# A change to a kernel

A Trainium2 kernel in raw Bass. Each change is traced through the code before it is run; then its result is given, and at the end why.

## The inputs

From the reference program:

~~~python
kernel_name = 'mk_adaln_ffn_d4_seqx_r8_c55d27'
~~~

The reference program's inputs, by name, type and shape:

~~~text
x: float32 [64, 32, 512]
itok_B_3_7: int32 [64]
itok_B_2_6: int32 [64]
itok_Bx16_0_63: int32 [64, 16]
itok_B_207_1644: int32 [64]
itok_B_0_30: int32 [64]
L0_cond_weight: float32 [8, 512, 512]
L0_ffn_gate_w: float32 [512, 8]
L0_ffn_up_w: float32 [512, 1024]
L0_ffn_down_w: float32 [1024, 512]
L0_ffn_fc1_w: float32 [512, 256]
L0_ffn_fc2_w: float32 [256, 512]
L0_ffn_expert_w: float32 [256, 256]
L0_ffn_ln_gamma: float32 [512]
L0_ffn_ln_beta: float32 [512]
L1_cond_W_gate: float32 [1376, 512]
L1_cond_W_up: float32 [1376, 512]
L1_cond_W_down: float32 [512, 1376]
L1_cond_A_gate: float32 [1, 16, 16, 512]
L1_cond_B_gate: float32 [1, 16, 1376, 16]
L1_cond_A_up: float32 [1, 16, 16, 512]
L1_cond_B_up: float32 [1, 16, 1376, 16]
L1_cond_A_down: float32 [1, 16, 16, 1376]
L1_cond_B_down: float32 [1, 16, 512, 16]
L1_ffn_W_base: float32 [512, 512]
L1_ffn_b_base: float32 [512]
L1_ffn_W_gate: float32 [8, 512]
L1_ffn_W_thr: float32 [1, 512]
L1_ffn_b_thr: float32 [1]
L1_ffn_A: float32 [8, 16, 512]
L1_ffn_B: float32 [8, 512, 16]
L2_cond_Wq: float32 [4096, 512]
L2_cond_Wk: float32 [1024, 512]
L2_cond_Wv: float32 [1024, 512]
L2_cond_Wo: float32 [512, 4096]
L2_cond_q_norm_w: float32 [128]
L2_cond_k_norm_w: float32 [128]
L2_cond_k_cache: float32 [64, 32, 8, 128]
L2_cond_v_cache: float32 [64, 32, 8, 128]
L2_ffn_W_base: float32 [512, 512]
L2_ffn_b_base: float32 [512]
L2_ffn_W_router: float32 [8, 512]
L2_ffn_A: float32 [8, 16, 512]
L2_ffn_B: float32 [8, 512, 16]
L3_cond_weights: float32 [32, 32, 32]
L3_ffn_W: float32 [512, 512]
L3_ffn_bias: float32 [512]
L3_ffn_A: float32 [16, 16, 512]
L3_ffn_Bf: float32 [16, 512, 16]
L3_ffn_coeffs: float32 [16]
L3_ffn_scales: float32 [16]
~~~

## The kernel

This version passes the check below. Parts that the changes do not touch are left out, as marked.

~~~python
from contextlib import ExitStack
import numpy as np
import concourse.bass as bass
from concourse import mybir
F32 = mybir.dt.float32
F32R = mybir.dt.float32r
I32 = mybir.dt.int32
U32 = mybir.dt.uint32
ALU = mybir.AluOpType
ACT = mybir.ActivationFunctionType
AX = mybir.AxisListType.X
P = 128
NT = 16
NB = 64
D = 512
FT = 11
SCALE = 1.0 / float(np.sqrt(128))
S_ = slice(None)
class Stage:
    def __init__(self, nc, name):
        self.nc, self.name = nc, name
        self.mem, self.marks = ExitStack(), ExitStack()
        self.sems = []
    def sb(self, name, shape, dt=F32):
        return self.mem.enter_context(self.nc.sbuf_tensor(f"{self.name}_{name}", shape, dt))
    def ps(self, name, shape):
        return self.mem.enter_context(self.nc.psum_tensor(f"{self.name}_{name}", shape, F32))
    def pair(self, name, shape):
        return self.sb(name + "H", shape, F32R), self.sb(name + "L", shape, F32R)
    def sem(self, name):
# ... lines 31 to 47 stand in the diff
    def sem(self, k):
        return self.sems[k % self.n]
    def at(self, k, part=None):
        return 16 * (self.each * (k // self.n) + (part or self.each))
    def landed(self, k, part=None):
        return self.sem(k), self.at(k, part)
class Chain:
    def __init__(self, sem):
        self.sem, self.n = sem, 0
# ... lines 57 to 61 left out
class Weights:
    def __init__(self, st, n, cols, tiles, name="stage"):
        self.tiles = tiles
        self.raw = st.slots(name, n, [P, cols])
        self.hi, self.lo_v, self.lo_g = st.sem(name + "_hi"), st.sem(name + "_lov"), st.sem(name + "_log")
# ... lines 67 to 69 left out
    def view(self, k):
        h = self.tiles[k][0]
        kn, n = h.shape[1], h.shape[2]
# ... lines 73 to 84 left out
    def fetch(self, sp, k):
        if k >= self.raw.n:
            self.ready(sp, k - self.raw.n)
        sp.dma_start(self.view(k), self.tiles[k][2]).then_inc(self.raw.sem(k), 16)
    def high(self, act, k):
        act.wait_ge(self.raw.sem(k), self.raw.at(k))
        act.activation(self.tiles[k][0], self.view(k), ACT.Copy).then_inc(self.hi, 1)
    def low(self, e, k):
        h, l, _ = self.tiles[k]
        e.wait_ge(self.hi, k + 1)
        e.tensor_tensor(l, self.view(k), h.bitcast(F32), ALU.subtract).then_inc(self.lo_g if self.by_pool(k) else self.lo_v, 1)
class Front:
    def __init__(self, st, src, ident, ahead, dst, sems=None):
        self.src, self.ident, self.dst = src, ident, dst
        self.nat = st.slots("nat", ahead, [P, D], sems=sems)
        self.ps = [st.ps(f"frontp{i}", [P, 4, P]) for i in range(2)]
        self.turned, self.hi, self.lo = st.sem("turned"), st.sem("front_hi"), st.sem("front_lo")
    def fetch(self, sp, t):
        if t >= self.nat.n:
            sp.wait_ge(self.turned, t - self.nat.n + 1)
        sp.dma_start(self.nat[t][:, :], self.src[t * P:(t + 1) * P, :]).then_inc(self.nat.sem(t), 16)
    def gather(self, pool, t, rows):
        if t >= self.nat.n:
            pool.wait_ge(self.turned, t - self.nat.n + 1)
        pool.indirect_dma_start(self.nat[t][:, :], None, self.src,
                                bass.IndirectOffsetOnAxis(ap=rows[:, t:t + 1], axis=0)).then_inc(self.nat.sem(t), 16)
# ... lines 111 to 117 left out
    def high(self, act, t):
        act.wait_ge(self.turned, t + 1)
        act.activation(self.dst(t)[0], self.ps[t % 2][:, :, :], ACT.Copy).then_inc(self.hi, 1)
    def low(self, dve, t):
        h, l = self.dst(t)
        dve.wait_ge(self.hi, t + 1)
        dve.tensor_tensor(l, self.ps[t % 2][:, :, :], h.bitcast(F32), ALU.subtract).then_inc(self.lo, 1)
def sl(pair, *at):
    return pair[0][at], pair[1][at]
def mm3(pe, out, ks, start=True, stop=True):
    n = 3 * len(ks)
    for m, ((ah, al), (bh, bl)) in enumerate(ks):
        for z, (a, b) in enumerate(((ah, bh), (ah, bl), (al, bh))):
            i = pe.matmul(out, a, b, start=start and m + z == 0, stop=stop and 3 * m + z == n - 1)
    return i
def low_part(e, pair, src):
    return e.tensor_tensor(pair[1], src, pair[0].bitcast(F32), ALU.subtract)
# ... lines 135 to 138 left out
def l0_cond(nc, A, S):
    st = Stage(nc, "l0c")
# ... lines 141 to 163 left out
    x_hi, x_lo, mm, copied = st.sem("x_hi"), st.sem("x_lo"), st.sem("mm"), st.sem("copied")
# ... lines 165 to 169 left out
    with nc.Block() as block:
# ... lines 171 to 190 left out
        def _(act):
            r = [act.alloc_register(f"actlane{m}") for m in range(8)]
            def high(s):
                if s >= NG:
                    return
                if s >= NX:
                    act.wait_ge(mm, s - NX + 1)
                if s % 2 == 0:
                    act.reg_load(r[0:min(8, NL - 4 * s)], src[0:1, 4 * s:min(4 * s + 8, NL)])
                for j in range(4):
                    v = act.snap(r[4 * (s % 2) + j], min_val=0, max_val=NB - 1)
                    act.activation(lane(xm[s % NX][0], j), xs[:, :, bass.ds(v * 32, 32)], ACT.Copy).then_inc(x_hi, 1)
# ... lines 203 to 221 left out
            def low(s):
                if s >= NG:
                    return
                if s % 2 == 0:
                    dve.reg_load(r[0:min(8, NL - 4 * s)], src[0:1, 4 * s:min(4 * s + 8, NL)])
                for j in range(4):
                    v = dve.snap(r[4 * (s % 2) + j], min_val=0, max_val=NB - 1)
                    h, l = (lane(z, j) for z in xm[s % NX])
                    dve.wait_ge(x_hi, 4 * s + j + 1)
                    dve.tensor_tensor(l, xs[:, :, bass.ds(v * 32, 32)], h.bitcast(F32), ALU.subtract).then_inc(x_lo, 1)
# ... lines 232 to 273 left out
        def _(pe):
# ... lines 275 to 285 left out
            def group(s, k, passes, first=False, last=False):
                at = own[s % 8] + k * 8 * D
# ... lines 288 to 316 left out
def l0_ffn(nc, A, S, before):
    st = Stage(nc, "l0f")
# ... lines 319 to 329 left out
    half = st.sb("eps", [P, 2])
# ... lines 331 to 370 left out
    def bank(cb, i):
        return pw[(24 * cb + i) % 6]
# ... lines 373 to 567 left out
def l1_up(nc, A, S, before):
    st = Stage(nc, "l1u")
    ident, _ = S["ident"]
    C, NC = 256, 8
# ... lines 572 to 578 left out
    xT = [st.pair(f"xT{i}", [P, 4, C]) for i in range(2)]
# ... lines 580 to 593 left out
    before_x = S["x1_stores"]
# ... lines 595 to 602 left out
    def bank(*key):
        return pw[use[key] % 6][:, 0:C]
    def bank_free(pe, *key):
        u = use[key] - 6
        if u >= 0:
            kind, c, i = used[u]
# ... lines 609 to 791 left out
def l1_down(nc, A, S, before):
    st = Stage(nc, "l1d")
    C = 256
# ... lines 795 to 821 left out
    def bank(cb, i):
        return pw[(6 * cb + i) % 8]
# ... lines 824 to 830 left out
    with nc.Block() as block:
# ... lines 832 to 834 left out
            def fetch(cb, ks):
                for k in ks:
                    i = FT * cb + k
                    if i >= 4:
                        a_ready(sp, i - 4)
                    sp.dma_start(raw[i][:, :], S["act"][k * P:(k + 1) * P, cb * D:(cb + 1) * D]).then_inc(raw.sem(i), 16)
# ... lines 841 to 875 left out
            def low(cb, ks):
                for k in ks:
                    if k % 2:
                        i = FT * cb + k
                        pool.wait_ge(a_hi, i + 1)
                        low_part(pool, sl(ap[i % NA], S_, S_), raw[i][:, :]).then_inc(a_lo_g, 1)
# ... lines 882 to 890 left out
        def _(act):
            def high(cb, ks):
                for k in ks:
                    i = FT * cb + k
                    act.wait_ge(*raw.landed(i))
                    if i >= NA:
                        act.wait_ge(a_used, i - NA + 1)
                    act.activation(ap[i % NA][0][:, :], raw[i][:, :], ACT.Copy).then_inc(a_hi, 1)
# ... lines 899 to 925 left out
            def low(cb, ks):
                for k in ks:
                    if k % 2 == 0:
                        i = FT * cb + k
                        dve.wait_ge(a_hi, i + 1)
                        low_part(dve, sl(ap[i % NA], S_, S_), raw[i][:, :]).then_inc(a_lo_v, 1)
# ... lines 932 to 1010 left out
class Rope:
    def __init__(self, st, A, S):
        self.A = A
        self.posi, self.posi_in = st.const("posi", [P, NT], I32)
        self.pcol, self.pcol_in = st.const("pcol", [P, 1])
        self.invf, self.invf_in = st.const("invf", [P, 64])
        self.ws = {n: st.const(f"w{n}", [P, P]) for n in ("q", "k")}
        self.pos = st.sb("pos", [P, NT])
        self.fr, self.kk = st.sb("fr", [P, NT, 64]), st.sb("kk", [P, NT, 64])
        self.angle, self.sines, self.made_v, self.made_g = (st.sem(n) for n in ("angle", "sines", "rope_v", "rope_g"))
        self.tabs = S["rope"]
        S["rope_made"] = self.made_v, self.made_g
    def fetch(self, sp):
        sp.dma_start(self.posi[:, :], self.A["seqcol"]).then_inc(self.posi_in, 16)
        sp.dma_start(self.pcol[:, :], self.A["pcol"]).then_inc(self.pcol_in, 16)
        sp.dma_start(self.invf[:, :], self.A["invf"]).then_inc(self.invf_in, 16)
        for n in ("q", "k"):
            w, w_in = self.ws[n]
            sp.dma_start(w[:, :], row_bc(self.A[f"{n}norm"], P)).then_inc(w_in, 16)
    def weights(self, n, lo):
        half = slice(0, 64) if lo else slice(64, P)
        return self.ws[n][0][:, half].unsqueeze(1).broadcast_to([P, NT, 64])
    def on_vector(self, dve):
# ... lines 1034 to 1064 left out
        dve.tensor_scalar(kk, kk, -1.0, float(np.pi / 2), ALU.mult, ALU.add).then_inc(angle, 1)
# ... lines 1066 to 1081 left out
        if tt in (8, 9):
# ... lines 1083 to 1088 left out
class Blocks:
    def __init__(self, st, A, S):
        self.A = A
        self.bd = S["bd"]
        self.wg, self.wg_in = S["wg"]
        self.jm, self.jm_in = st.const("jm", [P, 4])
        self.wx = st.sb("wx", [P, NT, 4, 32])
        self.masked, self.hi, self.lo = st.sem("wx_masked"), st.sem("bd_hi"), st.sem("bd_lo")
        S["bd_made"] = self.lo
    def fetch(self, sp):
        sp.dma_start(self.jm[:, :], self.A["jmask"]).then_inc(self.jm_in, 16)
    def on_vector(self, dve):
        dve.wait_ge(self.wg_in, 16 * NB)
        dve.wait_ge(self.jm_in, 16)
        for m in range(4):
# ... lines 1104 to 1108 left out
            low_part(dve, sl(self.bd, S_, gs, S_, S_), self.wx[:, gs, :, :]).then_inc(self.lo, 1)
            yield
    def on_scalar(self, act, tt):
        if 2 <= tt < 6:
            m = tt - 2
            gs = slice(4 * m, 4 * m + 4)
            act.wait_ge(self.masked, 4 * m + 4)
            act.activation(self.bd[0][:, gs, :, :], self.wx[:, gs, :, :], ACT.Copy).then_inc(self.hi, 1)
    def on_pool(self, pool, tt):
        pass
def moe(nc, A, S, before, kind, Beside):
    st = Stage(nc, f"moe{kind}")
    beside = Beside(st, A, S)
# ... lines 1122 to 1131 stand in the diff
    po = [st.ps(f"po{i}", [P, D]) for i in range(2)]
    sm = [st.sb(f"sm{i}", [P, 64]) for i in range(4)]
# ... lines 1134 to 1136 left out
    xr = st.slots("xr", 6, [P, D], each=2)
    w = Weights(st, 2, 2048, [(*sl(gc, S_, S_, S_), rows_of(A[f"gc{kind}"], 0, 4)),
                              (*sl(base, S_, S_, S_), rows_of(A[f"base{kind}"], 0, 4)),
                              (*sl(bt, S_, S_, S_), A[f"bt{kind}"].unsqueeze(1))])
    bias, bias_in = st.const("bias", [P, D])
# ... lines 1142 to 1151 left out
    with nc.Block() as block:
        @block.sync
        def _(sp):
            def fetch(tt):
                if tt < NT:
                    if tt >= 6:
                        sp.wait_ge(d_lo, tt - 5)
                    sp.dma_start(dr[tt][:, :, :], rows_of(S["d"], 0, 4)[:, :, tt * P:(tt + 1) * P]).then_inc(dr.sem(tt), 16)
            def old(tt):
                if tt < NT:
                    if tt >= 6:
                        sp.wait_ge(*xr.landed(tt - 6, 2))
# ... lines 1164 to 1169 left out
            for k in range(first, end):
                sp.wait_ge(*before_d.landed(k))
# ... lines 1172 to 1175 left out
            sp.dma_start(bias[:, :], row_bc(A[f"b{kind}"], D)).then_inc(bias_in, 16)
# ... lines 1177 to 1188 left out
        def _(pool):
            w.low(pool, 2)
            pool.wait_ge(bias_in, 16)
            for tt in range(NT):
                pool.wait_ge(*xr.landed(tt, 1))
# ... lines 1194 to 1236 left out
        def _(dve):
# ... lines 1238 to 1295 left out
            def lora(tt):
                if tt < NT:
                    dve.wait_ge(h_hi, tt + 1)
                    low_part(dve, sl(hT[tt % 4], S_, S_), pt[tt % 2][:, 0:P]).then_inc(h_lo, 1)
# ... lines 1300 to 1323 left out
        def _(pe):
            def gates(tt):
                if tt < NT:
# ... lines 1327 to 1329 left out
                    mm3(pe, pl[tt % 4][:, 0:G + P], [(sl(dT[tt % 8], S_, k, S_), sl(gc, S_, k, S_)) for k in range(4)]).then_inc(gate_mm, 1)
# ... lines 1331 to 1341 left out
            for tt in range(NT):
# ... lines 1343 to 1347 left out
                mm3(pe, ps[:, :], [(sl(dT[tt % 8], S_, k, S_), sl(base, S_, k, S_)) for k in range(4)], stop=False)
                lora(tt + 1)
                pe.wait_ge(h_lo, tt + 1)
                mm3(pe, ps[:, :], [(sl(hT[tt % 4], S_, S_), sl(bt, S_, 0, S_))], start=False).then_inc(out_mm, 1)
# ... lines 1352 to 1354 left out
    S[dst + "_stores"] = xr
    return st
# ... lines 1357 to 1365 stand in the diff
    nat = st.slots("nat", 2, [P, D])
    tabs = S["rope"]
    made_v, made_g = S["rope_made"]
    qs = [st.sb(f"qs{i}", [P, 5, P]) for i in range(2)]
    vs = st.slots("vs", 2, [P, P])
# ... lines 1371 to 1374 left out
    qo = st.slots("qo", 2, [P, 4, 2, P], F32R)
    ko = st.slots("ko", 2, [P, 2, P], F32R)
    half_set, x_turned, x_hi, x_lo = (st.sem(n) for n in ("half_set", "x_turned", "x_hi", "x_lo"))
    qkv_mm, q_copied, v_copied, squared, turned_by = (st.sem(n) for n in ("qkv_mm", "q_copied", "v_copied", "squared", "rotated"))
    summed, varied, rooted, cosed, joined, scaled = (st.sem(n) for n in ("summed", "varied", "rooted", "cosed", "joined", "scaled"))
    turned, o_hi, o_lo = (st.sem(n) for n in ("turned", "o_hi", "o_lo"))
    st0, st0_in = S["stage"]
# ... lines 1382 to 1387 stand in the diff
        if n < NT - 2:
            use["x", n + 2] = len(use)
# ... lines 1390 to 1392 left out
    def bank(*key):
        return pt[use[key] % 2]
    with nc.Block() as block:
        @block.sync
        def _(sp):
# ... lines 1398 to 1402 left out
            def stores(n):
                hg, tt = steps[n]
                half, h4 = divmod(hg, 4)
                sp.wait_ge(o_lo, 2 * n + 1)
                sp.dma_start(S["qT"][half, 4 * tt:4 * tt + 4, :, h4, :].rearrange("b d x -> d b x"),
                             qo[n][:, :, :, :].rearrange("p b z x -> p b (z x)").bitcast(F32)).then_inc(qo.sem(n), 16)
# ... lines 1409 to 1416 stand in the diff
            x_tile(1)
            w.fetch(sp, 3)
# ... lines 1419 to 1426 stand in the diff
                    w.fetch(sp, 4 * hg + 4 + begin[tt])
                sp.wait_ge(v_copied, n + 1)
                sp.dma_start(S["vn"][tt * P:(tt + 1) * P, hg * P:(hg + 1) * P], vs[n][:, :]).then_inc(vs.sem(n), 16)
# ... lines 1430 to 1439 stand in the diff
            pool.wait_ge(made_v, 4)
            lo, hi = slice(0, 64), slice(64, P)
            for n, (hg, tt) in enumerate(steps):
# ... lines 1443 to 1454 left out
                pool.tensor_tensor(f[:, 10:15], f[:, 5:10], half[:, :], ALU.pow).then_inc(rooted, 1)
        @block.scalar
        def _(act):
            def high(k):
                if k >= 8:
                    act.wait_ge(qkv_mm, NT * (k // 4 - 1))
                w.high(act, k)
# ... lines 1462 to 1468 stand in the diff
                act.wait_ge(rooted, n + 1)
                for h in range(5):
                    act.activation(o[:, h, :], o[:, h, :], ACT.Copy, scale=f[:, 10 + h:11 + h]).then_inc(scaled, 1)
            def turned_parts(n):
                ps = bank("q", n)
                act.wait_ge(turned, n + 1)
                if n >= 2:
                    act.wait_ge(*qo.landed(n - 2))
                act.activation(qo[n][:, :, 0, :].rearrange("p b (h s) -> p h b s", h=4),
                               ps[:, 0:4, :].rearrange("p h (b s) -> p h b s", b=4), ACT.Copy).then_inc(o_hi, 1)
                if n >= 2:
                    act.wait_ge(*ko.landed(n - 2))
                act.activation(ko[n][:, 0, :], ps[:, 4, :], ACT.Copy).then_inc(o_hi, 1)
# ... lines 1482 to 1485 left out
            for n, (hg, tt) in enumerate(steps):
# ... lines 1487 to 1491 left out
                act.wait_ge(qkv_mm, n + 1)
# ... lines 1493 to 1495 left out
                act.activation(q[:, :, :].rearrange("p h d -> p (h d)"), ps[:, 0:640], ACT.Copy).then_inc(q_copied, 1)
                if n >= 2:
                    act.wait_ge(*vs.landed(n - 2))
                act.activation(vs[n][:, :], ps[:, 640:768], ACT.Copy).then_inc(v_copied, 1)
# ... lines 1500 to 1502 left out
                act.activation(sq[n % 2][:, :, :], q[:, :, :], ACT.Square).then_inc(squared, 1)
                if n >= 1:
# ... lines 1505 to 1510 stand in the diff
        @block.vector
        def _(dve):
# ... lines 1513 to 1519 stand in the diff
                low_part(dve, [qo[n][:, :, z, :].rearrange("p b (h s) -> p h b s", h=4) for z in range(2)],
                         ps[:, 0:4, :].rearrange("p h (b s) -> p h b s", b=4)).then_inc(o_lo, 1)
                dve.wait_ge(o_hi, 2 * n + 2)
                low_part(dve, [ko[n][:, z, :] for z in range(2)], ps[:, 4, :]).then_inc(o_lo, 1)
# ... lines 1524 to 1529 left out
            for n, (hg, tt) in enumerate(steps):
# ... lines 1531 to 1545 left out
                dve.tensor_tensor(o[:, 4, :], q[:, 4, :], tabs["k"][0][:, tt, :], ALU.mult).then_inc(cosed, 1)
                dve.wait_ge(cosed, 2 * n + 2)
                dve.wait_ge(turned_by, 4 * n + 4)
# ... lines 1549 to 1554 stand in the diff
        def _(pe):
            def bank_free(*key):
                u = use[key] - 2
                if u >= 0:
                    kind, i = used[u]
                    if kind == "x":
                        pe.wait_ge(x_lo, i + 1)
                    else:
                        pe.wait_ge(o_lo, 2 * i + 2)
            def tokens(t):
                if t < NT:
                    pe.wait_ge(*nat.landed(t))
                    bank_free("x", t)
                    for k in range(4):
                        i = pe.transpose(bank("x", t)[:, k, :], nat[t][:, k * P:(k + 1) * P], ident[:, :])
                    i.then_inc(x_turned, 1)
            def turn(n):
                pe.wait_ge(scaled, 5 * n + 5)
                bank_free("q", n)
                for h in range(5):
                    i = pe.transpose(bank("q", n)[:, h, :], qn[n % 3][:, h, :], ident[:, :])
                i.then_inc(turned, 1)
# ... lines 1577 to 1583 stand in the diff
                if tt == 0:
                    w.ready_to(pe, 4 * hg + 3)
# ... lines 1586 to 1592 stand in the diff
            turn(N - 2)
# ... lines 1594 to 1600 stand in the diff
    KV = 17 * 32
    G = 2 * NB
    U = G * 4
# ... lines 1604 to 1611 stand in the diff
    iota, iota_in = st.const("iota", [P, KV])
# ... lines 1613 to 1622 stand in the diff
    ps_s = [st.ps(f"s{i}", [P, 1024]) for i in range(2)]
    ps_t = [st.ps(f"t{i}", [P, 4, P]) for i in range(2)]
# ... lines 1625 to 1631 left out
    chunk_hi, chunk_v, chunk_g = (st.sem(n) for n in ("chunk_hi", "chunk_v", "chunk_g"))
    pages_v, pages_g, keyed, masked, cleared = (st.sem(n) for n in ("pages_v", "pages_g", "keyed", "masked", "cleared"))
    score_mm, maxed, negated, exped = (st.sem(n) for n in ("score_mm", "maxed", "negated", "exped"))
    inverted, scaled, newed = (st.sem(n) for n in ("inverted", "scaled", "newed"))
    turned, new_turned, t_copied, new_copied, pv_mm, o_copied = (
# ... lines 1637 to 1652 stand in the diff
        if g >= 2:
            e.wait_ge(score_mm, 4 * (g - 1))
        e.reg_load(r[0:len(js)], tab[0:1, b * 16 + js[0]:b * 16 + js[0] + len(js)])
        for m, j in enumerate(js):
            v = e.snap(r[m], min_val=0, max_val=63)
            e.tensor_copy(K[:, j:j + 1, :, :].rearrange("p a z n -> p a (z n)"),
                          Kall[:, bass.ds(v, 1), :, :].rearrange("p a z n -> p a (z n)")).then_inc(mark, 1)
    def chunk_tiles(n):
        half, m = divmod(n, 4)
        return [Kall[:, 16 * m:16 * m + 16, z, :] for z in range(2)]
# ... lines 1663 to 1665 left out
    with nc.Block() as block:
        @block.sync
        def _(sp):
# ... lines 1669 to 1675 stand in the diff
                half, b = divmod(g, NB)
# ... lines 1677 to 1684 stand in the diff
            def fetch_new_values(g):
                half, b = divmod(g, NB)
# ... lines 1687 to 1690 left out
                for h in range(4):
                    sp.dma_start(Nr[g][32 * h:32 * h + 32, h, :],
                                 S["vn"][b * 32:(b + 1) * 32, (4 * half + h) * P:(4 * half + h + 1) * P]).then_inc(Nr.sem(g), 16)
# ... lines 1694 to 1709 stand in the diff
                    half, b = divmod(pv // 4, NB)
                    k = pv // 8
                    sp.wait_ge(o_copied, pv + 1)
                    sp.dma_start(S["ao"][16 * half:16 * half + 16, :, b // 2 * 64:(b // 2 + 1) * 64].rearrange("h d t -> d h t"),
                                 ao[k][:, :, :, :].rearrange("p g h t -> p (g h) t")).then_inc(ao.sem(k), 16)
                if sc is not None:
                    g, hg = divmod(sc, 4)
                    if hg == 1:
# ... lines 1718 to 1723 stand in the diff
        @block.gpsimd
# ... lines 1725 to 1740 stand in the diff
                if hg == 1:
                    if g >= 2:
                        pool.wait_ge(pv_mm, 4 * (g - 1))
                    pool.indirect_dma_start(Vr[g][:, :], None, A["v"],
                                            bass.IndirectOffsetOnAxis(ap=rows[:, half, b:b + 1], axis=0)).then_inc(Vr.sem(g), 16)
                n = g + 1
                if n < G and n != NB and hg == 0:
                    page_copies(pool, r, n, range(4, 16), pages_g)
                if change.get(sc) == 5:
                    low(5)
                if change.get(sc) == 7:
                    for m in range(4, 8):
                        chunk_done(pool, m)
                    page_copies(pool, r, n, range(10, 16), pages_g)
        @block.scalar
# ... lines 1756 to 1768 stand in the diff
                    act.wait_ge(turned, tr + 1)
                    if tr >= 2:
                        act.wait_ge(pv_mm, tr - 1)
                    act.activation(ptr[tr % 2][:, :, :], ps_t[tr % 2][:, :, :], ACT.Copy).then_inc(t_copied, 1)
                if pv is not None:
                    g, hg = divmod(pv, 4)
                    k = pv // 8
                    act.wait_ge(pv_mm, pv + 1)
                    if pv % 8 == 0 and k >= 2:
                        act.wait_ge(*ao.landed(k - 2))
                    act.activation(ao[k][:, hg, :, 32 * (g % 2):32 * (g % 2) + 32],
                                   ps_x[pv % 2][:, P:256].rearrange("p (h s) -> p h s", h=4), ACT.Copy).then_inc(o_copied, 1)
                if sc is not None:
# ... lines 1782 to 1787 left out
                    if sc in change:
                        high(change[sc])
        @block.vector
# ... lines 1791 to 1808 stand in the diff
            for h in range(2):
# ... lines 1810 to 1824 stand in the diff
                    g, hg = divmod(sc, 4)
                    s = str_[sc % 4]
# ... lines 1827 to 1869 left out
        def _(pe):
            for i in range(U + LV):
                sc, nm, tr, pv = units(i)
                if sc is not None:
                    g, hg = divmod(sc, 4)
                    Q, K, s = Qr[g], Kr[g % 2], ps_s[sc % 2]
                    c = slice(32 * hg, 32 * hg + 32)
                    if hg == 0:
                        pe.wait_ge(*Qr.landed(g))
                        pe.wait_ge(pages_v, copied_v(g))
                        pe.wait_ge(pages_g, copied_g(g))
                        pe.wait_ge(keyed, g + 1)
# ... lines 1882 to 1915 left out
def l2_out(nc, A, S, before):
    st = Stage(nc, "l2o")
# ... lines 1918 to 1925 left out
    N = len(steps)
# ... lines 1927 to 1929 left out
    with nc.Block() as block:
        @block.sync
        def _(sp):
            def fetch(n):
                if n < N:
                    cb, k = steps[n]
                    if n >= 6:
                        sp.wait_ge(a_lo, n - 5)
                    sp.dma_start(a[n][:, :], S["ao"][k, :, cb * D:(cb + 1) * D]).then_inc(a.sem(n), 16)
                    if weights_at(n) is not None:
                        w.fetch(sp, weights_at(n))
# ... lines 1941 to 1958 left out
        def _(act):
            def high(n):
                if n < N:
                    act.wait_ge(*a.landed(n))
                    if n >= 4:
                        act.wait_ge(out_mm, n - 3)
                    act.activation(parts[n % 4][0][:, :], a[n][:, :], ACT.Copy).then_inc(a_hi, 1)
# ... lines 1966 to 1985 left out
            def low(n):
                if n < N:
                    dve.wait_ge(a_hi, n + 1)
                    low_part(dve, sl(parts[n % 4], S_, S_), a[n][:, :]).then_inc(a_lo, 1)
# ... lines 1990 to 2017 left out
def l3(nc, A, S, before):
    st = Stage(nc, "l3")
    base = st.pair("base", [P, 4, D])
# ... lines 2021 to 2028 left out
    sc, sc_in = st.const("sc", [P, 2])
# ... lines 2030 to 2038 left out
    x_hi, x_lo, biased, c_mm, c_hi, c_lo, out_mm, added = (
        st.sem(n) for n in ("x_hi", "x_lo", "biased", "c_mm", "c_hi", "c_lo", "out_mm", "added"))
    b_scaled, b_hi, b_lo, a_hi, a_lo = (st.sem(n) for n in ("b_scaled", "b_hi", "b_lo", "a_hi", "a_lo"))
    fold_mm, folded, base_hi, base_lo = (st.sem(n) for n in ("fold_mm", "folded", "base_hi", "base_lo"))
    before_x = S["x3_stores"]
    with nc.Block() as block:
# ... lines 2045 to 2105 left out
        def _(dve):
# ... lines 2107 to 2131 left out
            for k in range(4):
                dve.wait_ge(base_hi, k + 1)
                low_part(dve, sl(base, S_, k, S_), whole[:, k, :]).then_inc(base_lo, 1)
# ... lines 2135 to 2144 left out
        def _(pe):
            def mixed(tt):
                if tt < NT:
                    pe.wait_ge(x_lo, tt + 1)
# ... lines 2149 to 2156 left out
            for k in range(4):
                if k >= 2:
                    pe.wait_ge(folded, k - 1)
                mm3(pe, pm[k % 2][:, :], [(sl(a3, S_, m, slice(k * P, (k + 1) * P)), sl(b3, S_, m, S_)) for m in range(2)]).then_inc(fold_mm, 1)
# ... lines 2161 to 2163 left out
            for tt in range(NT):
# ... lines 2165 to 2169 left out
                mm3(pe, po[tt % 3][:, :], [(sl(cT[tt % 3], S_, k, S_), sl(base, S_, k, S_)) for k in range(4)]).then_inc(out_mm, 1)
# ... lines 2171 to 2174 left out
def build(nc, A, out):
    def dram(name, shape, dt=F32):
        return nc.dram_tensor(name, shape, dt, kind="Internal").ap()
    S = {"y0": dram("s_y0", (P * (NB // 4 + 7), D))}
# ... lines 2179 to 2185 left out
    for n in ("x1", "x2", "x3"):
        S[n] = dram("s_" + n, (2048, D))
    outer = ExitStack()
    with outer:
        S["wg"] = (outer.enter_context(nc.sbuf_tensor("wg", [P, NT, 32], F32)), outer.enter_context(nc.semaphore("wgs")))
        S["gather_in"] = [outer.enter_context(nc.semaphore(f"gather_in{i}")) for i in range(4)]
        S["values_in"] = [outer.enter_context(nc.semaphore(f"values_in{i}")) for i in range(2)]
        S["lanes"] = outer.enter_context(nc.sbuf_tensor("lanes", [P, NT], I32))
        S["ident"] = (outer.enter_context(nc.sbuf_tensor("ident", [P, P], F32)), outer.enter_context(nc.semaphore("s_ident")))
        st = l0_cond(nc, A, S)
        st = l0_ffn(nc, A, S, st)
# ... lines 2197 to 2203 stand in the diff
            st = moe(nc, A, S, st, 1, Rope)
            st = l2_qkv(nc, A, S, st)
        st = l2_attn(nc, A, S, st)
        stage.close()
        st = l2_out(nc, A, S, st)
        with ExitStack() as mid:
            S["bd"] = tuple(mid.enter_context(nc.sbuf_tensor(f"bd{q}", [P, NT, 4, 32], F32R)) for q in "HL")
            st = moe(nc, A, S, st, 2, Blocks)
            l3(nc, A, S, st)
def kernel(**inputs):
# ... lines 2214 to 2246 left out
    wq = inputs["L2_cond_Wq"].reshape(8, 512, D)
# ... lines 2248 to 2274 left out
    A = {n: nc.dram_tensor("in_" + n, a.shape, mybir.dt.from_np(a.dtype), kind="ExternalInput").ap()
         for n, a in arrays.items()}
# ... lines 2277 to 2280 left out
~~~

## The check

Each version is built for the chip and then run in the instruction-level simulator with its race detector on. The run must end, and the outputs must be finite and agree with the reference within bounds. A version can fail by a data race, a semaphore race, a deadlock, NaN or inf, wrong values, a read of memory that it has not written, or a refusal by the build. The simulator fills memory that was never written with NaN and refuses most reads of bytes that still belong to an earlier tile. The race detector takes semaphore waits and drains, with what follows from them, as order. Queue order serves between TensorE's matmuls and transposes, except in the row-tile case below; on another engine it does not order a compute instruction's write after an earlier compute instruction's read, whatever the distance. It also counts as data races, when nothing orders them, two engines on one PSUM bank and 32-partition quadrant, reads included; two matmuls from different row tiles of one tiling mode into one bank and quadrant; and two Pool instructions in which different Q7 cores both read or both write the same 16 partitions, the cores being counted from each operand's start partition. A wait on an engine's compute instruction covers its earlier compute instructions. Most reads of SBUF or PSUM bytes last written under another tensor's name are refused, padding included.

## Change 1, to the kernel above

~~~diff
--- before.py
+++ after.py
@@ -31,17 +31,17 @@
         s = self.marks.enter_context(self.nc.semaphore(f"{self.name}_{name}"))
         self.sems.append(s)
         return s
-    def slots(self, name, n, shape, dt=F32, each=1, sems=None):
-        return Slots(self, name, n, shape, dt, each, sems)
+    def slots(self, name, n, shape, dt=F32, each=1, sems=None, bufs=None):
+        return Slots(self, name, n, shape, dt, each, sems, bufs)
     def const(self, name, shape, dt=F32):
         return self.sb(name, shape, dt), self.sem(name)
     def clear(self, sp):
         for s in self.sems:
             sp.sem_clear(s)
 class Slots:
-    def __init__(self, st, name, n, shape, dt, each, sems):
+    def __init__(self, st, name, n, shape, dt, each, sems, bufs):
         self.n, self.each = n, each
-        self.bufs = [st.sb(f"{name}{i}", shape, dt) for i in range(n)]
+        self.bufs = bufs or [st.sb(f"{name}{i}", shape, dt) for i in range(n)]
         self.sems = sems or [st.sem(f"{name}{i}") for i in range(n)]
     def __getitem__(self, k):
         return self.bufs[k % self.n]
@@ -1122,10 +1122,18 @@
     G = 10 if kind == 1 else 8
     src, dst = ("x1", "x2") if kind == 1 else ("x2", "x3")
     ident, _ = S["ident"]
-    base = st.pair("base", [P, 4, D])
-    gc = st.pair("gc", [P, 4, G + P])
-    bt = st.pair("bt", [P, 1, D])
-    dT = [st.pair(f"dT{i}", [P, 4, P]) for i in range(8)]
+    pair = st.pair
+    if kind == 1:
+        room = S["cache"][:, :, :, :].rearrange("p a z n -> p (a z n)")
+        taken = [0]
+        def pair(name, shape):
+            n = int(np.prod(shape[1:]))
+            at, taken[0] = taken[0], taken[0] + 2 * n
+            return tuple(room[:, at + z * n:at + z * n + n].rearrange("p (a n) -> p a n", a=shape[1]) for z in range(2))
+    base = pair("base", [P, 4, D])
+    gc = pair("gc", [P, 4, G + P])
+    bt = pair("bt", [P, 1, D])
+    dT = [pair(f"dT{i}", [P, 4, P]) for i in range(8)]
     dr = st.slots("dr", 6, [P, 4, P])
     pl = [st.ps(f"pl{i}", [P, D]) for i in range(4)]
     pt = [st.ps(f"pt{i}", [P, D]) for i in range(2)]
@@ -1357,9 +1365,14 @@
 def l2_qkv(nc, A, S, before):
     st = Stage(nc, "l2q")
     ident, _ = S["ident"]
-    xT = st.pair("xT", [P, 4, 2048])
-    wq = [st.pair(f"w{i}", [P, 4, 768]) for i in range(2)]
+    K0, (q0, q0_in), (kn0, kn0_in) = S["keys"], S["q0"], S["kn0"]
+    home = S["cache"][:, :, :, :].rearrange("p (t a) z n -> p t z a n", z=2, a=4)
+    xT = [(home[:, t, 0], home[:, t, 1]) for t in range(NT)]
+    wq = [(K0[:, 0:12, :, :].rearrange("p a z n -> p (a z n)").rearrange("p (k n) -> p k n", k=4),
+           S["head"][:, :].rearrange("p (k n) -> p k n", k=4)), st.pair("w1", [P, 4, 768])]
     w = Weights(st, 3, 768, [(*sl(wq[hg % 2], S_, slice(k, k + 1), S_), rows_of(A["wqkv"][hg], k, 1)) for hg in range(8) for k in range(4)])
+    tab, tab_in = st.const("tab", [1, 16], I32)
+    part_hi, part_lo = st.sem("part_hi"), st.sem("part_lo")
     pa = [st.ps(f"pa{i}", [P, 1024]) for i in range(2)]
     pt = [st.ps(f"pt{i}", [P, 8, P]) for i in range(2)]
     half = st.sb("eps", [P, 5])
@@ -1382,6 +1395,12 @@
     before_x = S["x2_stores"]
     steps = [(hg, tt) for hg in range(8) for tt in range(NT)]
     N = len(steps)
+    def key_part(i, z):
+        if i < 4:
+            return K0[:, 4 * i:4 * i + 4, z, :]
+        return S["cache"][:, 4 * (i - 4):4 * (i - 3), z, :]
+    def key_part_in(i):
+        return st0_in[i % 4], 64 + 16 * (i // 4)
     begin, finish = {0: 0, 1: 1, 6: 2, 8: 3}, {5: 0, 7: 1, 10: 2, 12: 3}
     use = {("x", 0): 0, ("x", 1): 1}
     for n in range(N + 2):
@@ -1409,8 +1428,19 @@
                 sp.wait_ge(o_lo, 2 * n + 2)
                 sp.dma_start(S["kn"][half, tt, :, h4, :],
                              ko[n][:, :, :].rearrange("p z x -> p (z x)").bitcast(F32)).then_inc(ko.sem(n), 16)
+            def page(j):
+                if j % 8 == 0:
+                    sp.reg_load(r, tab[0:1, j:j + 8])
+                v = sp.snap(r[j % 8], min_val=0, max_val=63)
+                sp.dma_start(st0[:, j:j + 1, :], A["kT"][0, bass.ds(v, 1)].rearrange("a p n -> p a n")).then_inc(st0_in[j // 4], 16)
+            def cache_pages(i):
+                sp.wait_ge(part_lo, i - 3)
+                sp.dma_start(st0[:, 4 * (i % 4):4 * (i % 4) + 4, :],
+                             A["kT"][0, 4 * (i - 4):4 * (i - 3)].rearrange("a p n -> p a n")).then_inc(st0_in[i % 4], 16)
+            r = [sp.alloc_register(f"sppage{m}") for m in range(8)]
             for k in range(3):
                 w.fetch(sp, k)
+            sp.dma_start(tab[:, :], A["table"].rearrange("(a n) -> a n", a=1)[:, 0:16]).then_inc(tab_in, 16)
             for k in range(10, 16):
                 sp.wait_ge(*before_x.landed(k))
             x_tile(0)
@@ -1419,8 +1449,18 @@
             x_tile(2)
             x_tile(3)
             for n, (hg, tt) in enumerate(steps):
-                if n == 7 * NT:
-                    sp.dma_start(st0[:, :, :], A["kT"][0, 0:16].rearrange("a p n -> p a n")).then_inc(st0_in, 16)
+                if n == 5 * NT:
+                    sp.wait_ge(tab_in, 16)
+                if hg == 5:
+                    page(tt)
+                if hg == 7 and tt >= 1:
+                    cache_pages(tt + 3)
+                if n == 7 * NT + 1:
+                    sp.wait_ge(qkv_mm, 7 * NT)
+                    sp.wait_ge(*qo.landed(3 * NT))
+                    sp.dma_start(q0.rearrange("p h z x -> p h (z x)").bitcast(F32), S["qT"][0, 0]).then_inc(q0_in, 16)
+                    sp.wait_ge(*ko.landed(3 * NT))
+                    sp.dma_start(kn0.rearrange("p h z x -> p h (z x)").bitcast(F32), S["kn"][0, 0]).then_inc(kn0_in, 16)
                 if hg == 0:
                     x_tile(tt + 4)
                 if hg < 7 and tt in begin:
@@ -1430,10 +1470,13 @@
                 if n >= 2:
                     stores(n - 2)
             stores(N - 2)
+            cache_pages(19)
             stores(N - 1)
             before.clear(sp)
         @block.gpsimd
         def _(pool):
+            for k in range(10, 16):
+                pool.wait_ge(*before_x.landed(k))
             pool.memset(half[:, :], -0.5).then_inc(half_set, 1)
             w.low(pool, 2)
             pool.wait_ge(half_set, 1)
@@ -1462,7 +1505,7 @@
             def tokens(t):
                 if t < NT:
                     act.wait_ge(x_turned, t + 1)
-                    act.activation(xT[0][:, :, t * P:(t + 1) * P], bank("x", t)[:, 0:4, :], ACT.Copy).then_inc(x_hi, 1)
+                    act.activation(xT[t][0], bank("x", t)[:, 0:4, :], ACT.Copy).then_inc(x_hi, 1)
             def scale(n):
                 o, f = qn[n % 3], r5[n % 3]
                 act.wait_ge(joined, n + 1)
@@ -1505,6 +1548,13 @@
                     scale(n - 1)
                 if n >= 2:
                     turned_parts(n - 2)
+                if hg == 7:
+                    act.wait_ge(*key_part_in(tt))
+                    if tt < 4:
+                        act.wait_ge(qkv_mm, 7 * NT)
+                    else:
+                        act.wait_ge(qkv_mm, 7 * NT + tt - 3)
+                    act.activation(key_part(tt, 0), st0[:, 4 * (tt % 4):4 * (tt % 4) + 4, :], ACT.Copy).then_inc(part_hi, 1)
             scale(N - 1)
             turned_parts(N - 2)
             turned_parts(N - 1)
@@ -1513,7 +1563,7 @@
             def tokens(t):
                 if t < NT:
                     dve.wait_ge(x_hi, t + 1)
-                    low_part(dve, sl(xT, S_, S_, slice(t * P, (t + 1) * P)), bank("x", t)[:, 0:4, :]).then_inc(x_lo, 1)
+                    low_part(dve, xT[t], bank("x", t)[:, 0:4, :]).then_inc(x_lo, 1)
             def turned_parts(n):
                 ps = bank("q", n)
                 dve.wait_ge(o_hi, 2 * n + 1)
@@ -1549,6 +1599,9 @@
                 dve.tensor_tensor(o[:, :, :], o[:, :, :], r[:, :, :], ALU.add).then_inc(joined, 1)
                 if n >= 2:
                     turned_parts(n - 2)
+                if hg == 7:
+                    dve.wait_ge(part_hi, tt + 1)
+                    low_part(dve, [key_part(tt, z) for z in range(2)], st0[:, 4 * (tt % 4):4 * (tt % 4) + 4, :]).then_inc(part_lo, 1)
             turned_parts(N - 2)
             turned_parts(N - 1)
         @block.tensor
@@ -1577,7 +1630,6 @@
             tokens(0)
             tokens(1)
             for n, (hg, tt) in enumerate(steps):
-                c = slice(tt * P, (tt + 1) * P)
                 if hg == 0:
                     tokens(tt + 2)
                     pe.wait_ge(x_lo, tt + 1)
@@ -1586,7 +1638,7 @@
                 if n >= 2:
                     pe.wait_ge(v_copied, n - 1)
                 for cols in (slice(0, 512), slice(512, 768)):
-                    i = mm3(pe, pa[n % 2][:, cols], [(sl(xT, S_, k, c), sl(wq[hg % 2], S_, k, cols)) for k in range(4)])
+                    i = mm3(pe, pa[n % 2][:, cols], [(sl(xT[tt], S_, k, S_), sl(wq[hg % 2], S_, k, cols)) for k in range(4)])
                 i.then_inc(qkv_mm, 1)
                 if n >= 2:
                     turn(n - 2)
@@ -1594,7 +1646,7 @@
             turn(N - 1)
     st.mem.close()
     before.marks.close()
-    S["qkv_stores"] = [(r, N - 2 + i) for r in (qo, ko, vs) for i in range(2)]
+    S["qkv_stores"] = qo, ko, vs
     return st
 def l2_attn(nc, A, S, before):
     st = Stage(nc, "l2a")
@@ -1604,8 +1656,8 @@
     LT, LV = 5, 6
     ident, _ = S["ident"]
     st0, st0_in = S["stage"]
-    stage = [(st0, st0_in)] + [st.const(f"stage{i}", [P, 16, P]) for i in range(2)]
-    Kall = st.sb("Kall", [P, NB, 2, P], F32R)
+    stage = [(st0, st.sem("stage0"))] + [st.const(f"stage{i}", [P, 16, P]) for i in (1, 2)]
+    Kall, K0, (q0, q0_in), (kn0, kn0_in) = S["cache"], S["keys"], S["q0"], S["kn0"]
     tab, tab_in = st.const("tab", [1, NB * 16], I32)
     tabx, tabx_in = st.const("tabx", [P, NB], I32)
     pr, pr_in = st.const("pr", [P, 2])
@@ -1613,10 +1665,10 @@
     seqi, seqi_in = st.const("seqi", [P, NB], I32)
     rows, rows_set = st.const("rows", [P, 2, NB], I32)
     seq, seq_set = st.const("seq", [P, NB])
-    Kr = [st.sb(f"K{i}", [P, 17, 2, P], F32R) for i in range(2)]
+    Kr = [K0, st.sb("K1", [P, 17, 2, P], F32R)]
     Vr = st.slots("V", 2, [P, 4 * D], sems=S["values_in"])
-    Qr = st.slots("Q", 2, [P, 4, 2, P], F32R)
-    kr = st.slots("kn", 1, [P, 4, 2, P], F32R)
+    Qr = st.slots("Q", 2, None, bufs=[q0, st.sb("Q1", [P, 4, 2, P], F32R)], sems=[q0_in, st.sem("Q1")])
+    kr = st.slots("kn", 1, None, bufs=[kn0], sems=[kn0_in])
     Nr = st.slots("vn", 2, [P, 4, P], each=4)
     Br = [st.sb(f"B{i}", [P, KV]) for i in range(2)]
     ao = st.slots("ao", 2, [P, 4, 4, 64])
@@ -1637,16 +1689,16 @@
         st.sem(n) for n in ("turned", "new_turned", "t_copied", "new_copied", "pv_mm", "o_copied"))
     change = {4 * (NB - 2) + 2: 4, 4 * (NB - 2) + 3: 5, 4 * (NB - 1): 6, 4 * (NB - 1) + 2: 7}
     def by_pool(n):
-        return n in (1, 5)
+        return n == 5
     def chunk_done(e, n):
         if by_pool(n):
-            e.wait_ge(chunk_g, 1 if n == 1 else 2)
+            e.wait_ge(chunk_g, 1)
         else:
-            e.wait_ge(chunk_v, {0: 1, 2: 2, 3: 3, 4: 4, 6: 5, 7: 6}[n])
+            e.wait_ge(chunk_v, {3: 1, 4: 2, 6: 3, 7: 4}[n])
     def copied_v(g):
-        return 4 * (g + 1) + 6 * (2 if g >= NB else 1)
+        return 4 * g + (6 if g >= NB else 0)
     def copied_g(g):
-        return 12 * (g + 1) - 6 * (2 if g >= NB else 1)
+        return 12 * g - (6 if g >= NB else 0)
     def page_copies(e, r, g, js, mark):
         half, b = divmod(g, NB)
         K = Kr[g % 2]
@@ -1669,7 +1721,7 @@
             def start_chunk(n):
                 half, m = divmod(n, 4)
                 buf, sem = stage[n % 3]
-                if n >= 3:
+                if n >= 6:
                     chunk_done(sp, n - 3)
                 sp.dma_start(buf[:, :, :], A["kT"][half, 16 * m:16 * m + 16].rearrange("a p n -> p a n")).then_inc(sem, 16)
             def fetch(g):
@@ -1677,8 +1729,7 @@
                 if b % 4 == 0:
                     if g:
                         sp.wait_ge(keyed, g)
-                    sp.dma_start(kr[g // 4][:, :, :, :].rearrange("p h z x -> p h (z x)").bitcast(F32),
-                                 S["kn"][half, b // 4]).then_inc(kr.sem(g // 4), 16)
+                    sp.dma_start(kn0.rearrange("p h z x -> p h (z x)").bitcast(F32), S["kn"][half, b // 4]).then_inc(kr.sem(g // 4), 16)
                 if g >= 2:
                     sp.wait_ge(score_mm, 4 * (g - 1))
                 sp.dma_start(Qr[g][:, :, :, :].rearrange("p h z x -> p h (z x)").bitcast(F32), S["qT"][half, b]).then_inc(Qr.sem(g), 16)
@@ -1694,16 +1745,11 @@
             sp.dma_start(tab[:, :], A["table"].rearrange("(a n) -> a n", a=1)).then_inc(tab_in, 16)
             sp.dma_start(tabx[:, :], A["tabx"]).then_inc(tabx_in, 16)
             sp.dma_start(pr[:, :], A["p8"]).then_inc(pr_in, 16)
-            start_chunk(1)
-            start_chunk(2)
             sp.dma_start(iota[:, :], A["iota544"]).then_inc(iota_in, 16)
             sp.dma_start(seqi[:, :], row_bc(A["seq"], NB)).then_inc(seqi_in, 16)
-            start_chunk(3)
-            for r, k in S["qkv_stores"]:
-                sp.wait_ge(*r.landed(k))
-            fetch(0)
-            for n in range(4, 7):
-                start_chunk(n)
+            for r in S["qkv_stores"]:
+                for k in range(8 * NT - 2, 8 * NT):
+                    sp.wait_ge(*r.landed(k))
             for i in range(U + LV):
                 sc, nm, tr, pv = units(i)
                 if pv is not None and pv % 8 == 7:
@@ -1718,6 +1764,8 @@
                         fetch_new_values(g)
                     if hg == 0 and g + 1 < G:
                         fetch(g + 1)
+                    if sc in (4, 8, 12):
+                        start_chunk(sc // 4 + 3)
                     if change.get(sc) == 4:
                         start_chunk(7)
             before.clear(sp)
@@ -1725,16 +1773,13 @@
         def _(pool):
             r = [pool.alloc_register(f"poolpage{m}") for m in range(12)]
             def low(n):
-                pool.wait_ge(chunk_hi, n + 1)
+                pool.wait_ge(chunk_hi, n - 2)
                 low_part(pool, chunk_tiles(n), stage[n % 3][0][:, :, :]).then_inc(chunk_g, 1)
             for z in Nr.bufs:
                 pool.memset(z[:, :, :], 0.0).then_inc(cleared, 1)
             pool.wait_ge(rows_set, 2)
             pool.wait_ge(tab_in, 16)
-            low(1)
-            for n in range(4):
-                chunk_done(pool, n)
-            page_copies(pool, r, 0, range(10, 16), pages_g)
+            chunk_done(pool, 3)
             for sc in range(U):
                 g, hg = divmod(sc, 4)
                 half, b = divmod(g, NB)
@@ -1756,13 +1801,15 @@
         def _(act):
             def high(n):
                 buf, sem = stage[n % 3]
-                act.wait_ge(sem, 16 * (n // 3 + 1))
-                if n >= 4:
+                if n == 3:
+                    for z in st0_in:
+                        act.wait_ge(z, 128)
+                else:
+                    act.wait_ge(sem, 32 if n == 7 else 16)
                     act.wait_ge(pages_v, copied_v(NB - 1))
                     act.wait_ge(pages_g, copied_g(NB - 1))
                 act.activation(chunk_tiles(n)[0], buf[:, :, :], ACT.Copy).then_inc(chunk_hi, 1)
-            for n in range(4):
-                high(n)
+            high(3)
             for i in range(U + LV):
                 sc, nm, tr, pv = units(i)
                 if tr is not None:
@@ -1791,18 +1838,23 @@
         def _(dve):
             r = [dve.alloc_register(f"dvepage{m}") for m in range(8)]
             def low(n):
-                dve.wait_ge(chunk_hi, n + 1)
+                dve.wait_ge(chunk_hi, n - 2)
                 low_part(dve, chunk_tiles(n), stage[n % 3][0][:, :, :]).then_inc(chunk_v, 1)
-            def mask(g):
+            def new_keys(g):
                 half, b = divmod(g, NB)
                 dve.wait_ge(*kr.landed(g // 4))
                 if g >= 2:
                     dve.wait_ge(score_mm, 4 * (g - 1))
                 dve.tensor_copy(Kr[g % 2][:, 16, :, :].rearrange("p z (h s) -> p h z s", h=4),
-                                kr[0][:, :, :, 32 * (b % 4):32 * (b % 4) + 32]).then_inc(keyed, 1)
+                                kn0[:, :, :, 32 * (b % 4):32 * (b % 4) + 32]).then_inc(keyed, 1)
+            def mask(g):
+                half, b = divmod(g, NB)
+                if g:
+                    new_keys(g)
                 if g >= 2:
                     dve.wait_ge(maxed, 4 * (g - 1))
                 dve.tensor_scalar(Br[g % 2][:, :], iota[:, :], seq[:, b:b + 1], -1e30, ALU.is_ge, ALU.mult).then_inc(masked, 1)
+            new_keys(0)
             dve.wait_ge(tabx_in, 16)
             dve.wait_ge(pr_in, 16)
             dve.wait_ge(tab_in, 16)
@@ -1810,15 +1862,11 @@
                 dve.tensor_scalar(rows[:, h, :], tabx[:, :], 8.0, pr[:, h:h + 1], ALU.mult, ALU.add).then_inc(rows_set, 1)
             dve.wait_ge(seqi_in, 16)
             dve.tensor_copy(seq[:, :], seqi[:, :]).then_inc(seq_set, 1)
-            for n in (0, 2, 3):
-                low(n)
-            for n in range(4):
-                chunk_done(dve, n)
-            page_copies(dve, r, 0, range(5), pages_v)
-            page_copies(dve, r, 0, range(5, 10), pages_v)
             dve.wait_ge(iota_in, 16)
             dve.wait_ge(seq_set, 1)
             mask(0)
+            low(3)
+            chunk_done(dve, 3)
             for i in range(U + LV):
                 sc, nm, tr, pv = units(i)
                 if sc is not None:
@@ -2197,7 +2245,14 @@
         st = l1_up(nc, A, S, st)
         st = l1_down(nc, A, S, st)
         stage = ExitStack()
-        S["stage"] = stage.enter_context(nc.sbuf_tensor("stage", [P, 16, P], F32)), outer.enter_context(nc.semaphore("s_stage"))
+        S["stage"] = (stage.enter_context(nc.sbuf_tensor("stage", [P, 16, P], F32)),
+                      [outer.enter_context(nc.semaphore(f"s_stage{i}")) for i in range(4)])
+        S["cache"] = stage.enter_context(nc.sbuf_tensor("cache", [P, NB, 2, P], F32R))
+        S["keys"] = stage.enter_context(nc.sbuf_tensor("keys", [P, 17, 2, P], F32R))
+        S["head"] = stage.enter_context(nc.sbuf_tensor("head", [P, 3072], F32R))
+        for i, n in enumerate(("q0", "kn0")):
+            S[n] = (S["head"][:, 1024 * i:1024 * i + 1024].rearrange("p (h z x) -> p h z x", h=4, z=2),
+                    outer.enter_context(nc.semaphore(f"s_{n}")))
         with ExitStack() as mid:
             S["rope"] = {n: tuple(mid.enter_context(nc.sbuf_tensor(f"{t}{n}", [P, NT, P], F32)) for t in ("cos", "sin"))
                          for n in ("q", "k")}
~~~

### Trace

1. Hunks in order.
- `Slots` gains `bufs`.
- `moe` with kind 1 carves base, gc, bt and dT out of `cache`. This removes 57,664 bytes per partition from its own stack.
- `l2_qkv`: xT becomes 16 views of `cache`. `wq[0]` becomes `keys` pages 0..11 plus `head`. `tab`, `part_hi` and `part_lo` are new.
- SP in `l2_qkv`: `page`, `cache_pages`, a tab load, and the q0/kn0 loads.
- Pool: six waits before the memset of `half`.
- ACT and DVE: key parts at hg 7. PE: new xT indexing.
- `l2_attn`: chunks 0..2 and the g=0 page copies are removed, counts are rebased, and Q0, kn0 and K0 are shared.
- `build`: `stage` gets four semaphores; `cache`, `keys` and `head` are new.

2. Do the views fit? In floats, base takes 4096, gc 4·138·2 = 1104, bt 1024 and dT 8·1024 = 8192. The sum is 14416 of the 16384 in `cache`. xT[t] is `cache` pages 4t..4t+3, both halves. `wq[0]` high is 12·256 = 3072 = 4·768 floats, and low is `head`, also 3072. The shapes agree.

3. Does an xT write hit moe data still being read? ACT writes xT[0] after `act.wait_ge(x_turned, t + 1)`. That increment comes from a PE transpose issued after all of moe's matmuls, so PE's reads of base and dT are covered. `low_part` on DVE waits on `x_hi`. Ordered.

4. The st0 semaphores. `page(j)` gives each of the four semaphores 4·16 = 64. `cache_pages(i)` for i = 4..18 in the loop plus 19 at the end adds 16 four times, reaching 128. Waits: i=0 needs 64, i=4 needs 80, i=15 needs 112, and `high(3)` in attention needs 128. Each reload waits `part_lo >= i-3`, so part i-4 has been read by both ACT and DVE. No partial count can meet a wait, since every wait asks for the full sum issued so far.

5. Overwrites at hg 7. For tt<4, ACT waits `qkv_mm >= 112`, so hg 6, the last user of `wq[0]`, is finished. At tt=4 it waits 113, so step 112 has read xT[0]. At tt=15 it waits 124, which covers xT[11]. The q0 and kn0 loads into `head` also wait for 112. Their DRAM sources come from steps 0, 16, 32 and 48, all in even slots, and landed(48) covers them. Sound.

6. Can SP stall for ever? At step n, `cache_pages(tt+3)` needs DVE's part of step n-1. DVE at n-1 runs `turned_parts(n-3)`, which needs qo.landed(n-5), and ACT at n-1 needs vs.landed(n-3). Those stores were issued earlier. `cache_pages(19)` needs 16 parts, which DVE finishes before its tail. No cycle.

7. Attention counts. `chunk_hi` for n=3 is 1 and for n=7 is 5, agreeing with `n - 2`. `chunk_v` is 3→1, 4→2, 6→3, 7→4; `chunk_g` is 5→1. At g=64, copied_v is 63·4+10 = 262 = 4·64+6, and copied_g is 63·12+6 = 762 = 12·64-6. Chunk 7 uses stage[1] a second time and waits 32. K0 is ordered for PE through `keyed`, which follows DVE's last `part_lo`. Q0's semaphore shows 16 for landed(0). All agree.

8. What lies under the new `l2_qkv` addresses? moe's stack shrank and so did `l2_qkv`'s, so old separations may have gone. Take offsets from the end of the rope tables, with memory reused as a stack.
- `l2_qkv`: `w1` is 2·12288 = 24576 bytes. Raw weight slots follow: 3·3072 = 9216, at 24576..33792. Then `tab` at 33792, and `half` just after.
- moe kind 1: Rope is about 64+4+256+512+512+64+4096+4096 = 9604; dr is 6·2048 = 12288, to 21892; sm is 1024, to 22916. Lines 1134 to 1136 are left out; hT, used as four pairs of [P,128], would add 4096 there. After that come xr (6·2048 = 12288), the weight staging and bias.
- xr therefore begins near 27,000 plus whatever else those lines hold. It is clear of the raw slots only if they hold at least 10,876 bytes in all.

9. Are xr's bytes still in use then? `old(tt)` waits `xr.landed(tt - 6, 2)` only to reuse a slot, so the stores of tiles 10..15, all six slots, are awaited first by `l2_qkv`. There SP runs `for k in range(3): w.fetch(sp, k)` and the `tab` load before `for k in range(10, 16): sp.wait_ge(*before_x.landed(k))`. `fetch` for k<3 has no wait. SP has presumably followed the compute by way of the stores it issued, but the stores' own SBUF reads are open. The Trainium skill's DMA page states that nothing orders DMAs across the 16 engines, and that only the completion semaphore tells that data has landed. SP queue order does not help.

10. Was this safe before? Earlier moe had xr at about 80580 plus the unseen lines, ending near 92868 plus them. The raw slots sat at 65536+49152 = 114688, far above xr, so no wait was needed. The change slides the raw slots down to 24576.

11. The new Pool wait guards `half`, just past 33792, with xr's landing. That suits xr lying under this region. Yet the raw slots and `tab`, immediately below it, are written by SP without that guard. The old `half`, at about 123904, had no such wait and would meet moe's old top of 111300 plus the unseen lines only if those exceeded about 12.6 KB. Those lines cannot be read.

12. Remaining places. The Pool waits use moe's semaphores, which SP clears at the end of `l2_qkv`, after stores that depend on Pool's `rooted`; that is ordered. moe's own start over `l1_down`'s memory is left out and is not judged.

13. Weighing: counts, views and the hg 7 hand-over hold. The fault expected first is the unguarded weight fetch into bytes that moe's last xr stores may still be reading, a data race between DMAs. It rests on the size of lines 1134 to 1136, so a pass stays possible. The forecast is a data race.

Verdict before the run: it fails with a data race (chance of passing: 33 in 100).

### Result

The version passed the check. It also gave the right result on a Trainium2 chip.

## Why change 1 passed

A near version failed with a data race:

~~~text
RaceCondition: Single-core race (core 0)
WRITE(l2q_eps) without proper synchronization with prior op READ(moe1_xr1) that updates moe1_xr1 to 96, but this WRITE only waited on moe1_xr1 >= 80 since its last clear or decrement (16 increments before that are not counted). The prior op is SDMA packets on HWDGE queue of SP (qSPDynamicHW) engines 0,1,2,3,4,5,6,7,8,9,10,11,12,13,14,15 (#625 on engine 0).
[cut]
~~~

From that version to this one:

~~~diff
--- before.py
+++ after.py
@@ -1476,4 +1476,6 @@
         @block.gpsimd
         def _(pool):
+            for k in range(10, 16):
+                pool.wait_ge(*before_x.landed(k))
             pool.memset(half[:, :], -0.5).then_inc(half_set, 1)
             w.low(pool, 2)
~~~

Space was the riskiest part. With moe's operands and `xT` in `cache`, and `wq[0]` in `keys` and `head`, the small buffers of `l2_qkv` slide down onto moe's `xr` slots.

Pool writes `half` (named `eps`) at its start. The near version lacks only the two Pool lines. Its message pairs that memset with an SP-queue DMA reading `moe1_xr1`, which completes at 96. With `each=2` that is `landed(13)`, the store of tile 13; Pool had seen only 80, that tile's load (`landed(13, 1)`). The waits for tiles 10 to 15 cover all six slots.

The rule is the DMA page's: the full completion increment shows a transfer is done; the message applies it to a read. Before the change `half` sat about 123,904 bytes past the rope tables, likely above moe's buffers.

SP's own unguarded `w.fetch(sp, k)` passed. Likely reason: it follows the stores on one queue, and the page says that when a later descriptor on one engine's queue completes, an earlier one has finished reading. Matching 128-partition transfers use the same engine per partition. The exact reason SP's writes pass, the `tab` load included, is shown by no message.

The trace in hindsight. Step 9 went wrong: "SP queue order does not help." It cited the absence of order across 16 engines, but the hazard was a write after an earlier read on one queue, and the same page says that an earlier descriptor has finished reading when a later one on that engine's queue completes, which is the likely reason the fetch passed. It did not ask whether the xr store and the weight fetch, both over 128 partitions, put a partition on the same engine. The wait page it relied on concerns data having landed, which matters for reading what was written.

Step 11 met the true risk: it saw that the Pool wait "suits xr lying under this region", then argued from its presence that SP needed it too. The difference is the queue: SP's writes are DMAs behind the stores on it, and Pool's memset is not, so it needs a wait. Step 8's condition for overlap is borne out for `half` by the message. The recounted sums in steps 2, 4, 5 and 7 stand. The passing run reports no race for step 13's fault.

To carry over. When a change moves buffers onto memory that an earlier stage's SP-queue stores still read, find the new first writer of those bytes on each engine and check that a write that is not a DMA on the stores' queue waits for their full completion count, or for that of a later DMA on the same queue that uses all their engines. For a DMA behind them on the same queue, ask separately which engine carries each partition before calling a write after read a race.
